# A change to a kernel

A Trainium2 kernel in raw Bass. Each change is traced through the code before it is run; then its result is given, and at the end why.

## The inputs

From the reference program:

~~~python
kernel_name = 'mk_flamingo_gated_d1_seqx_r8_e0e1d5'
~~~

The reference program's inputs, by name, type and shape:

~~~text
x: float32 [32, 64, 512]
ctx_4096: float32 [32, 64, 512]
g_xattn: float32 [1]
g_ffn: float32 [1]
L0_xattn_Wq: float32 [512, 512]
L0_xattn_bq: float32 [512]
L0_xattn_Wk: float32 [512, 512]
L0_xattn_bk: float32 [512]
L0_ffn_W_gate: float32 [512, 8]
L0_ffn_b_gate: float32 [8]
L0_ffn_W_e: float32 [8, 512, 512]
L0_ffn_b_e: float32 [8, 512]
~~~

## The kernel

This version passes the check below. Parts that the changes do not touch are left out, as marked.

~~~python
import concourse.bass as bass
from concourse import mybir
from contextlib import ExitStack
fp32 = mybir.dt.float32
fp32r = mybir.dt.float32r
fp16 = mybir.dt.float16
bf16 = mybir.dt.bfloat16
i32 = mybir.dt.int32
u32 = mybir.dt.uint32
ALU = mybir.AluOpType
ACT = mybir.ActivationFunctionType
AX = mybir.AxisListType
ds = bass.ds
P = 128
B, S, D = 32, 64, 512
E, TOPK = 8, 2
KC = D // P
N = B * S
TJ = 2
GT = TJ * P
GROUPS = N // GT
TILES = N // P
XR = 4
BLOCKS = (TOPK * N - E) // P + E
BU = 4
TURNS = (BLOCKS - 1) // BU
BW = BLOCKS + BLOCKS % 2
PIECES = E * KC
GP = PIECES // GROUPS
SCALE = float(D) ** -0.5
EPS = 1e-5
assert GROUPS % 2 == 0 and GP % 2 == 0 and BLOCKS > TURNS * BU
def gated_xattn_moe(nc, x, ctx_, g_x, g_f, Wq, bq, Wk, bk, Wg, bg, We, be, out):
# ... lines 34 to 37 left out
    h_dram = nc.dram_tensor("h_dram", [N, D], fp32, kind="Internal").ap()
    h_v = h_dram.rearrange("(g j p) d -> p g j d", j=TJ, p=P)
    ctx = ExitStack()
    with ctx:
        def sb_in(stack, name, shape, dt):
            return stack.enter_context(nc.sbuf_tensor(name, shape, dt))
        def sem(name):
            return ctx.enter_context(nc.semaphore(name))
        def sb(name, shape, dt):
            return sb_in(ctx, name, shape, dt)
        we_hi = sb("we_hi", [P, E * KC, D], fp32r)
        we_lo = sb("we_lo", [P, E * KC, D], fp32r)
        ident = sb("ident", [P, P], fp32)
        earlier = sb("earlier", [P, P], bf16)
# ... lines 52 to 58 stand in the diff
        half_neg = sb("half_neg", [P, TJ], fp32)
# ... lines 60 to 70 stand in the diff
        gate = sb("gate", [1, 1], fp32)
        add_at = sb("add_at", [P, BU], u32)
        expert_of = sb("expert_of", [1, BW], i32)
        s1 = ExitStack()
        x_sb = sb_in(s1, "x_sb", [P, XR, TJ, D], fp32)
        s0 = ExitStack()
# ... lines 77 to 83 stand in the diff
        gT = sb_in(s1, "gT", [P, KC, GT], fp32)
        cT = sb_in(s1, "cT", [P, TJ, KC, P], fp32)
        hT = sb_in(s1, "hT", [P, TJ, KC, P], fp32)
        c_sb = sb_in(s1, "c_sb", [P, 2, TJ, D], fp32)
        m_hi = sb_in(s1, "m_hi", [P, KC, D], fp32r)
        m_lo = sb_in(s1, "m_lo", [P, KC, D], fp32r)
        a_sb = sb_in(s1, "a_sb", [P, TJ, D], fp32)
        h_sb = sb_in(s1, "h_sb", [P, TJ, D], fp32)
        w_raw = sb_in(s1, "w_raw", [P, 2, D], fp32)
# ... lines 93 to 103 stand in the diff
        neg_peak = sb_in(s1, "neg_peak", [P, TJ], fp32)
        exp_sum = sb_in(s1, "exp_sum", [P, TJ], fp32)
        exp_inv = sb_in(s1, "exp_inv", [P, TJ], fp32)
        att_gain = sb_in(s1, "att_gain", [P, TJ], fp32)
        st1 = sb_in(s1, "st1", [P, TJ, 6], fp32)
        mv1 = sb_in(s1, "mv1", [P, TJ, 2], fp32)
        ve1 = sb_in(s1, "ve1", [P, TJ], fp32)
        rstd1 = sb_in(s1, "rstd1", [P, TJ], fp32)
        st2 = sb_in(s1, "st2", [P, TJ, 6], fp32)
        mv2 = sb_in(s1, "mv2", [P, TJ, 2], fp32)
        ve2 = sb_in(s1, "ve2", [P, TJ], fp32)
        rstd2 = sb_in(s1, "rstd2", [P, TJ], fp32)
        logit = sb_in(s1, "logit", [P, TJ, E], fp32)
        best = sb_in(s1, "best", [P, TJ, E], fp32)
        best_at = sb_in(s1, "best_at", [P, TJ, E], u32)
        best_f = sb_in(s1, "best_f", [P, TJ, TOPK], fp32)
        mask = sb_in(s1, "mask", [P, TJ, E], bf16)
        s1.close()
        s2 = ExitStack()
        be_sb = sb_in(s2, "be_sb", [P, E, D], fp32)
        in_slot = sb_in(s2, "in_slot", [P, TOPK * TILES, P], fp16)
        in_blk = sb_in(s2, "in_blk", [P, TOPK * TILES, BW], fp16)
        prod = sb_in(s2, "prod", [P, TILES, E], fp32)
        rank_of = sb_in(s2, "rank_of", [P, TOPK, TILES], fp32)
        first_of = sb_in(s2, "first_of", [P, TOPK, TILES], fp32)
        rank_i = sb_in(s2, "rank_i", [P, TOPK, TILES], i32)
        slot_i = sb_in(s2, "slot_i", [P, TOPK, TILES], i32)
        blk_i = sb_in(s2, "blk_i", [P, TOPK, TILES], i32)
        rank_blk = sb_in(s2, "rank_blk", [P, TOPK, TILES], fp32)
        count_i = sb_in(s2, "count_i", [P, E], i32)
        nblk_i = sb_in(s2, "nblk_i", [P, E], i32)
        nblk = sb_in(s2, "nblk", [P, E], fp32)
        blk_end = sb_in(s2, "blk_end", [P, E], fp32)
        blk_first = sb_in(s2, "blk_first", [P, E], fp32)
# ... lines 138 to 163 stand in the diff
        x_first = [sem(f"x_first{g}") for g in range(3)]
# ... lines 165 to 173 stand in the diff
        g_done = sem("g_done"); g_evac = sem("g_evac")
        scores_done = sem("scores_done"); peak_done = sem("peak_done"); neg_done = sem("neg_done")
        exp_done = sem("exp_done"); inv_done = sem("inv_done"); att_gain_done = sem("att_gain_done")
# ... lines 177 to 184 stand in the diff
        row_in = [sem(f"row_in{u}") for u in range(BU)]
        xT_done = sem("xT_done"); xT_hi_done = sem("xT_hi_done"); xT_lo_done = sem("xT_lo_done")
        y_done = sem("y_done"); y_biased = sem("y_biased"); y_ready = sem("y_ready"); added = sem("added")
        gather_known = sem("gather_known"); add_known = sem("add_known")
        block = ctx.enter_context(nc.Block())
        @block.sync
        def _(sp):
            sp.dma_start(wq_sb[:, :, :], Wq.rearrange("(p k) x -> p k x", p=P)).then_inc(proj_in, 16)
            sp.dma_start(wk_sb[:, :, :], Wk.rearrange("(p k) x -> p k x", p=P)).then_inc(proj_in, 16)
            sp.dma_start(x_sb[:, 0], x_v[:, 0]).then_inc(x_first[0], 16)
            sp.dma_start(bqk[:, 0, :], bq.rearrange("(p k) -> p k", p=P)).then_inc(bias_in, 16)
            sp.dma_start(bqk[:, 1, :], bk.rearrange("(p k) -> p k", p=P)).then_inc(bias_in, 16)
            sp.dma_start(x_sb[:, 1], x_v[:, 1]).then_inc(x_first[1], 16)
            sp.dma_start(c_sb[:, 0], c_v[:, 0]).then_inc(c_first, 16)
            sp.dma_start(gates[:, 0:1], g_x[None, :].to_broadcast([P, 1])).then_inc(small_in, 16)
            sp.dma_start(gates[:, 1:2], g_f[None, :].to_broadcast([P, 1])).then_inc(small_in, 16)
            sp.dma_start(bg_sb[:, :], bg[None, :].to_broadcast([P, E])).then_inc(small_in, 16)
            sp.dma_start(wg_sb[:, :, :], Wg.rearrange("(k p) e -> p k e", p=P)).then_inc(small_in, 16)
# ... lines 203 to 217 stand in the diff
                sp.wait_ge(pv_done, TJ * g + TJ)
# ... lines 219 to 241 stand in the diff
        @block.scalar
        def _(act):
            def load_w(n, buf):
                act.dma_start(w_raw[:, buf:buf + 1, :], we_v[:, ds(n, 1), :]).then_inc(w_in[buf], 16)
            def piece_hi(g, q, more):
                n = GP * g + q
                if more and (q or not isinstance(g, int) or g):
                    act.wait_ge(w_lo_done, n)
                    load_w(n + 1, (q + 1) % 2)
                act.wait_ge(w_in[q % 2], 16 * (GP // 2 * g + q // 2 + 1))
                nc.scalar.copy(we_hi[:, ds(n, 1), :], w_raw[:, q % 2:q % 2 + 1, :]).then_inc(w_hi_done, 1)
            load_w(0, 0)
            load_w(1, 1)
            act.wait_ge(small_in, 64)
            nc.scalar.activation(tanh_g[:, :], gates[:, :], ACT.Tanh).then_inc(tanh_done, 1)
            for c in range(KC):
                act.wait_ge(m_done, c + 1)
# ... lines 259 to 285 stand in the diff
                        e = nc.scalar.activation(p_sb[rr, j, r0:r0 + S], s_sb[rr, j], ACT.Exp,
# ... lines 287 to 303 stand in the diff
            group(GROUPS - 1, False, True)
            evac_h(GROUPS - 1)
            def block_hi(b, u):
                act.wait_ge(xT_done, b + 1)
                nc.scalar.copy(xT_hi[:, u], tbv[u]).then_inc(xT_hi_done, 1)
            with act.Fori(0, TURNS) as i:
                for u in range(BU):
                    block_hi(i * BU + u, u)
            for b in range(TURNS * BU, BLOCKS):
                block_hi(b, b % BU)
        @block.vector
        def _(dve):
# ... lines 316 to 319 left out
            nc.vector.memset(p_sb[:, :, :], 0.0).then_inc(const_done, 1)
            nc.vector.memset(ones8[:, :], 1.0)
            nc.vector.memset(taken[:, :], 0.0).then_inc(mask_step, 1)
            def stats1(q, g):
                for j in range(TJ):
                    nc.vector.bn_stats(st1[:, j], x_sb[:, ds(g % XR, 1), j]).then_inc(st1_step, 1)
                dve.drain()
                for j in range(TJ):
                    nc.vector.bn_aggr(mv1[:, j], st1[:, j]).then_inc(st1_step, 1)
                dve.wait_ge(st1_step, 5 * q + 4)
                nc.vector.tensor_scalar(ve1[:, :], mv1[:, :, 1], EPS, None, ALU.add).then_inc(st1_step, 1)
            def norm1(q, g, first):
                dve.wait_ge(rstd1_done, q + 1)
                for j in range(TJ):
                    if not first:
                        dve.wait_ge(aT_done, TJ * (q - 1) + j + 1)
                    nc.vector.tensor_scalar(a_sb[:, j], x_sb[:, ds(g % XR, 1), j], mv1[:, j, 0:1],
                                            rstd1[:, j:j + 1], ALU.subtract, ALU.mult).then_inc(a_ready, 1)
# ... lines 338 to 389 stand in the diff
                                            ALU.add, ALU.max, accum_out=peak[rr, j:j + 1]).then_inc(peak_done, 1)
# ... lines 391 to 438 stand in the diff
                    norm1(g + 2, g + 2, False)
# ... lines 440 to 457 stand in the diff
                    nc.vector.bn_stats(st2[:, j], x_sb[:, ds(g % XR, 1), j]).then_inc(st2_step, 1)
                dve.drain()
                for j in range(TJ):
# ... lines 461 to 483 stand in the diff
                if c:
                    after(2)
                nc.vector.tensor_tensor(prod[:, :, :], rank[:, :, :], chosen[:, c], ALU.mult).then_inc(route_step, 1)
                after(2 * c + 1)
                nc.vector.tensor_reduce(rank_of[:, c], prod[:, :, :], AX.X, ALU.add).then_inc(route_step, 1)
            after(4)
            nc.vector.tensor_copy(rank_i[:, :, :], rank_of[:, :, :]).then_inc(route_step, 1)
            after(5)
# ... lines 492 to 496 left out
            nc.vector.tensor_copy(slot_of[:, :, :], slot_i[:, :, :]).then_inc(route_step, 1)
            nc.vector.tensor_copy(rank_blk[:, :, :], blk_i[:, :, :]).then_inc(route_step, 1)
            dve.wait_ge(count_done, 1)
            nc.vector.tensor_scalar(count_i[:, :], cnt_ps, float(P - 1), None, ALU.add).then_inc(route_step, 1)
# ... lines 501 to 506 left out
            nc.vector.tensor_tensor_scan(blk_end[:, :], ones8[:, :], nblk[:, :], 0.0, ALU.mult,
                                         ALU.add).then_inc(route_step, 1)
            after(13)
            nc.vector.tensor_tensor(blk_first[:, :], blk_end[:, :], nblk[:, :], ALU.subtract).then_inc(route_step, 1)
            for c in range(TOPK):
                after(14 + 2 * c)
                nc.vector.tensor_tensor(prod[:, :, :], chosen[:, c], blk_first[:, None, :].to_broadcast([P, TILES, E]),
                                        ALU.mult).then_inc(route_step, 1)
                after(15 + 2 * c)
                nc.vector.tensor_reduce(first_of[:, c], prod[:, :, :], AX.X, ALU.add).then_inc(route_step, 1)
            after(18)
            nc.vector.tensor_tensor(blk_of[:, :, :], rank_blk[:, :, :], first_of[:, :, :],
                                    ALU.add).then_inc(route_step, 1)
            after(19)
            for c in range(TOPK):
                for t in range(TILES):
                    n = c * TILES + t
                    nc.vector.tensor_scalar(in_slot[:, n], iota_p[:, :], slot_of[:, c, t:t + 1], None,
                                            ALU.is_equal).then_inc(slot_hot, 1)
                    nc.vector.tensor_scalar(in_blk[:, n], iota_blk[:, :], blk_of[:, c, t:t + 1],
                                            token1[:, t:t + 1], ALU.is_equal, ALU.mult).then_inc(blk_hot, 1)
            nc.vector.tensor_tensor(past[:, :, :], iota_blk[0:1, :, None].to_broadcast([1, BW, E]),
                                    blk_end[0:1, None, :].to_broadcast([1, BW, E]), ALU.is_ge).then_inc(route_step, 1)
            after(20)
            nc.vector.tensor_reduce(n_past[:, :], past[:, :, :], AX.X, ALU.add).then_inc(route_step, 1)
# ... lines 532 to 535 left out
            nc.vector.tensor_scalar(gather_row[:, :], table_ps, -1.0, 0.0, ALU.add, ALU.max).then_inc(rows_known, 1)
            nc.vector.tensor_scalar(pad_at[:, :], table_ps, 0.0, pad_row[:, 0:1], ALU.is_equal,
                                    ALU.mult).then_inc(route_step, 1)
            after(22)
            nc.vector.scalar_tensor_tensor(add_row[:, :], table_ps, -1.0, pad_at[:, :], ALU.add,
                                           ALU.add).then_inc(rows_known, 1)
# ... lines 542 to 544 left out
            def block_lo(b, u):
                dve.wait_ge(xT_hi_done, b + 1)
                nc.vector.tensor_tensor(xT_lo[:, u], tbv[u], xT_hi[:, u].bitcast(fp32),
                                        ALU.subtract).then_inc(xT_lo_done, 1)
            def block_y(b, u, first):
                e = dve.value_load(expert_of[0:1, ds(b, 1)], min_val=0, max_val=E - 1)
                dve.wait_ge(y_done, b + 1)
                nc.vector.tensor_tensor(y_raw[:, u], yb[u][:, :], be_sb[:, ds(e, 1), :], ALU.add).then_inc(y_biased, 1)
# ... lines 553 to 555 left out
                nc.vector.tensor_scalar(y_sb[:, u], y_raw[:, u], 0.0, ffn_gain[:, 0:1], ALU.max,
                                        ALU.mult).then_inc(y_ready, 1)
# ... lines 558 to 570 left out
        def _(pool):
            def piece_lo(g, q):
                n = GP * g + q
                pool.wait_ge(w_hi_done, n + 1)
                nc.gpsimd.tensor_tensor(we_lo[:, ds(n, 1), :], w_raw[:, q % 2:q % 2 + 1, :],
                                        we_hi[:, ds(n, 1), :].bitcast(fp32), ALU.subtract).then_inc(w_lo_done, 1)
            def rstd(q, steps, var_eps, rstd_, done):
                pool.wait_ge(steps, 5 * q + 5)
                nc.gpsimd.tensor_tensor(rstd_[:, :], var_eps[:, :], half_neg[:, :], ALU.pow).then_inc(done, 1)
# ... lines 580 to 597 left out
            def group(g, ahead):
                if ahead:
                    rstd(g + 2, st1_step, ve1, rstd1, rstd1_done)
                for q in range(GP):
                    piece_lo(g, q)
                rstd(g, st2_step, ve2, rstd2, rstd2_done)
# ... lines 604 to 611 left out
            def add(b, u):
                pool.indirect_dma_start(out=out, out_offset=bass.IndirectOffsetOnAxis(ap=add_at[:, u:u + 1], axis=0),
                                        in_=y_sb[:, u, :], in_offset=None, compute_op=ALU.add).then_inc(added, 16)
# ... lines 615 to 618 left out
            pool.wait_ge(h_stored, 16 * GROUPS)
# ... lines 620 to 622 left out
            pool.wait_ge(x1_stored, 16 * GROUPS)
            pool.wait_ge(pad_stored, 16)
            def turn(b, u, first, more):
                v = (u + 1) % BU
                nc.gpsimd.tensor_copy(add_at[:, u:u + 1], add_row[:, ds(b, 1)]).then_inc(add_known, 1)
                if more:
                    pool.wait_ge(xT_done, b + 2)
                    nc.gpsimd.tensor_copy(gather_at[:, v:v + 1], gather_row[:, ds(b + BU + 1, 1)]).then_inc(gather_known, 1)
# ... lines 631 to 633 left out
                if not first:
                    pool.wait_ge(added, 16 * b)
                nc.gpsimd.tensor_tensor(gate[:, :], gate[:, :], gate[:, :], ALU.add)
                add(b, u)
# ... lines 638 to 645 left out
            with pool.Fori(1, TURNS - 1) as i:
# ... lines 647 to 652 left out
        def _(pe):
            def chunks4(dst, src, done, lane):
                for k in range(KC):
                    t = nc.tensor.transpose(dst[:, k * P:(k + 1) * P], src(k), ident[:, :])
                t.then_inc(done, 1)
            def product3(dst, k3, k_hi, k_lo, rhs_hi, rhs_lo):
                for k in range(k3):
                    nc.tensor.matmul(dst, k_hi(k), rhs_hi(k), start=(k == 0), stop=False)
                    nc.tensor.matmul(dst, k_hi(k), rhs_lo(k), start=False, stop=False)
                    last = nc.tensor.matmul(dst, k_lo(k), rhs_hi(k), start=False, stop=(k == k3 - 1))
                return last
            pe.wait_ge(proj_in, 32)
            for c in range(KC):
                for k in range(KC):
                    m = nc.tensor.matmul(m_ps[c][:, :], wq_sb[:, k, c * P:(c + 1) * P], wk_sb[:, k, :],
# ... lines 668 to 785 stand in the diff
                pe.wait_ge(blk_hot, n + 1)
                m = nc.tensor.matmul(table_ps, in_slot[:, n], in_blk[:, n], start=(n == 0), stop=(n == TOPK * TILES - 1))
            m.then_inc(table_done, 1)
            def transpose_rows(b, u, arrived):
                pe.wait_ge(row_in[u], arrived)
                chunks4(tb[u], lambda k: rows[:, u, k * P:(k + 1) * P], xT_done, u)
            def block_product(b, u, first):
                e = pe.value_load(expert_of[0:1, ds(b, 1)], min_val=0, max_val=E - 1)
                pe.wait_ge(xT_lo_done, b + 1)
                if not first:
                    pe.wait_ge(y_biased, b - BU + 1)
                product3(yb[u][:, :], KC, lambda k: xT_hi[:, u, k, :], lambda k: xT_lo[:, u, k, :],
                         lambda k: we_hi[:, ds(e * KC + k, 1), :], lambda k: we_lo[:, ds(e * KC + k, 1), :]).then_inc(y_done, 1)
# ... lines 799 to 804 left out
            with pe.Fori(1, TURNS) as i:
# ... lines 806 to 829 left out
~~~

## The check

Each version is built for the chip and then run in the instruction-level simulator with its race detector on. The run must end, and the outputs must be finite and agree with the reference within bounds. A version can fail by a data race, a semaphore race, a deadlock, NaN or inf, wrong values, a read of memory that it has not written, or a refusal by the build. The simulator fills memory that was never written with NaN and refuses most reads of bytes that still belong to an earlier tile. The race detector takes semaphore waits and drains, with what follows from them, as order. Queue order serves between TensorE's matmuls and transposes, except in the row-tile case below; on another engine it does not order a compute instruction's write after an earlier compute instruction's read, whatever the distance. It also counts as data races, when nothing orders them, two engines on one PSUM bank and 32-partition quadrant, reads included; two matmuls from different row tiles of one tiling mode into one bank and quadrant; and two Pool instructions in which different Q7 cores both read or both write the same 16 partitions, the cores being counted from each operand's start partition. A wait on an engine's compute instruction covers its earlier compute instructions. Most reads of SBUF or PSUM bytes last written under another tensor's name are refused, padding included.

## Change 1, to the kernel above

~~~diff
--- before.py
+++ after.py
@@ -52,7 +52,7 @@
         ones_b = sb("ones_b", [P, P], bf16)
         ones8 = sb("ones8", [P, E], fp32)
         iota_e = sb("iota_e", [P, E], fp32)
-        iota_p = sb("iota_p", [P, P], fp32)
+        iota_p = sb("iota_p", [P, P], fp16)
         iota_blk = sb("iota_blk", [P, BW], fp32)
         token1 = sb("token1", [P, TILES], fp32)
         pad_row = sb("pad_row", [P, 1], fp32)
@@ -60,11 +60,9 @@
         gates = sb("gates", [P, 2], fp32)
         tanh_g = sb("tanh_g", [P, 2], fp32)
         ffn_gain = sb("ffn_gain", [P, 1], fp32)
-        chosen = sb("chosen", [P, TOPK, TILES, E], fp32)
+        chosen = sb("chosen", [P, TOPK, TILES, E], bf16)
         rank = sb("rank", [P, TILES, E], fp32)
         taken = sb("taken", [P, E], bf16)
-        slot_of = sb("slot_of", [P, TOPK, TILES], fp32)
-        blk_of = sb("blk_of", [P, TOPK, TILES], fp32)
         gather_row = sb("gather_row", [P, BW], u32)
         add_row = sb("add_row", [P, BW], u32)
         gather_at = sb("gather_at", [P, BU], u32)
@@ -77,7 +75,7 @@
         wq_sb = sb_in(s0, "wq_sb", [P, KC, D], fp32)
         wk_sb = sb_in(s0, "wk_sb", [P, KC, D], fp32)
         bqk = sb_in(s0, "bqk", [P, 2, KC], fp32)
-        bq_rows = sb_in(s0, "bq_rows", [P, KC, P], fp32)
+        bk_rows = sb_in(s0, "bk_rows", [P, KC, P], fp32)
         s0.close()
         aT_hi = sb_in(s1, "aT_hi", [P, KC, GT], fp32r)
         aT_lo = sb_in(s1, "aT_lo", [P, KC, GT], fp32r)
@@ -93,11 +91,10 @@
         wg_sb = sb_in(s1, "wg_sb", [P, KC, E], fp32)
         bg_sb = sb_in(s1, "bg_sb", [P, E], fp32)
         w_vec = sb_in(s1, "w_vec", [P, KC], fp32)
-        u_vec = sb_in(s1, "u_vec", [P, KC, 2], fp32r)
+        u_rows = sb_in(s1, "u_rows", [P, D], fp32)
         bb = sb_in(s1, "bb", [P, 1], fp32)
         s_sb = sb_in(s1, "s_sb", [P, TJ, S], fp32)
         p_sb = sb_in(s1, "p_sb", [P, TJ, P], fp32)
-        pT_sb = sb_in(s1, "pT_sb", [P, TJ, P], fp32)
         row_sum = sb_in(s1, "row_sum", [P, TJ], fp32)
         row_term = sb_in(s1, "row_term", [P, TJ], fp32)
         peak = sb_in(s1, "peak", [P, TJ], fp32)
@@ -138,26 +135,27 @@
         past = sb_in(s2, "past", [1, BW, E], fp32)
         n_past = sb_in(s2, "n_past", [1, BW], fp32)
         pad_at = sb_in(s2, "pad_at", [P, BW], fp32)
+        slot_of = sb_in(s2, "slot_of", [P, TOPK, TILES], fp32)
+        blk_of = sb_in(s2, "blk_of", [P, TOPK, TILES], fp32)
         rows = sb_in(s2, "rows", [P, BU, D], fp32)
         xT_hi = sb_in(s2, "xT_hi", [P, BU, KC, P], fp32r)
         xT_lo = sb_in(s2, "xT_lo", [P, BU, KC, P], fp32r)
         y_raw = sb_in(s2, "y_raw", [P, BU, D], fp32)
         y_sb = sb_in(s2, "y_sb", [P, BU, D], fp32)
         s2.close()
-        tp = [ctx.enter_context(nc.psum_tensor(f"tp{i}", [P, D], fp32)) for i in range(2)]
+        tp = [ctx.enter_context(nc.psum_tensor(f"tp{i}", [P, D], fp32)) for i in range(3)]
         gb = [ctx.enter_context(nc.psum_tensor(f"gb{i}", [P, D], fp32)) for i in range(2)]
         sc = [ctx.enter_context(nc.psum_tensor(f"sc{i}", [P, D], fp32)) for i in range(2)]
-        pvb = ctx.enter_context(nc.psum_tensor("pvb", [P, D], fp32))
         mb = ctx.enter_context(nc.psum_tensor("mb", [P, D], fp32))
         m_ps = [gb[0], gb[1], sc[0], sc[1]]
-        w_ps, u_ps, bb_ps = mb[:, 0:KC], mb[:, KC:2 * KC], mb[:, 2 * KC:2 * KC + 1]
-        r_ps = mb[:, 16:16 + 2 * TJ].rearrange("p (j c) -> p j c", c=2)
+        w_ps, bb_ps, u_ps = mb[:, 0:KC], mb[:, KC:KC + 1], tp[2]
         l_ps = mb[:, 32:32 + TJ * E].rearrange("p (j e) -> p j e", e=E)
         rk_ps = mb[:, 64:64 + TJ * E].rearrange("p (j e) -> p j e", e=E)
         cnt_ps = mb[:, 96:96 + E]
-        table_ps = pvb[:, 0:BW]
-        tb = [tp[0], tp[1], mb, pvb]
+        table_ps = sc[0][:, 0:BW]
+        tb = [tp[0], tp[1], tp[2], mb]
         yb = [gb[0], gb[1], sc[0], sc[1]]
+        c_tp, a_tp, h_tp = (0, 1), (2, 0), (1, 2)
         tpv = [t[:, :].rearrange("p (k t) -> p k t", k=KC) for t in tp]
         tbv = [t[:, :].rearrange("p (k t) -> p k t", k=KC) for t in tb]
         proj_in = sem("proj_in"); bias_in = sem("bias_in"); small_in = sem("small_in")
@@ -165,9 +163,9 @@
         x_in = sem("x_in"); c_first = sem("c_first"); c_in = sem("c_in"); w_in = [sem(f"w_in{k}") for k in range(2)]; be_in = sem("be_in")
         x1_stored = sem("x1_stored"); h_stored = sem("h_stored"); pad_stored = sem("pad_stored")
         filled = sem("filled"); const_done = sem("const_done"); tanh_done = sem("tanh_done"); gain_done = sem("gain_done")
-        bq_spread = sem("bq_spread")
+        bk_spread = sem("bk_spread")
         m_done = sem("m_done"); vec_done = sem("vec_done"); m_hi_done = sem("m_hi_done"); m_lo_done = sem("m_lo_done")
-        vec_evac = sem("vec_evac"); u_hi_done = sem("u_hi_done")
+        vec_evac = sem("vec_evac")
         st1_step = sem("st1_step"); rstd1_done = sem("rstd1_done"); a_ready = sem("a_ready")
         aT_done = sem("aT_done"); aT_hi_done = sem("aT_hi_done"); aT_lo_done = sem("aT_lo_done")
         cT_done = sem("cT_done"); cT_evac = sem("cT_evac")
@@ -177,8 +175,8 @@
         pt_done = sem("pt_done"); pt_evac = sem("pt_evac"); pv_done = sem("pv_done"); x1_ready = sem("x1_ready")
         st2_step = sem("st2_step"); rstd2_done = sem("rstd2_done"); h_ready = sem("h_ready")
         hT_done = sem("hT_done"); hT_evac = sem("hT_evac"); logits_done = sem("logits_done"); mask_step = sem("mask_step")
-        mask_ready = sem("mask_ready"); misc_done = sem("misc_done"); row_summed = sem("row_summed")
-        misc_read = sem("misc_read")
+        mask_ready = sem("mask_ready"); ranks_done = sem("ranks_done"); row_summed = sem("row_summed")
+        ranks_read = sem("ranks_read"); terms_done = sem("terms_done"); logits_read = sem("logits_read")
         w_hi_done = sem("w_hi_done"); w_lo_done = sem("w_lo_done")
         count_done = sem("count_done"); route_step = sem("route_step"); slot_hot = sem("slot_hot"); blk_hot = sem("blk_hot")
         table_done = sem("table_done"); rows_known = sem("rows_known"); expert_known = sem("expert_known")
@@ -203,15 +201,16 @@
             sp.dma_start(x_sb[:, 2], x_v[:, 2]).then_inc(x_first[2], 16)
             sp.dma_start(c_sb[:, 1], c_v[:, 1]).then_inc(c_in, 16)
             sp.dma_start(x_sb[:, 3], x_v[:, 3]).then_inc(x_in, 16)
-            def store(g, first):
+            def store_x1(g):
                 sp.wait_ge(x1_ready, TJ * g + TJ)
                 sp.dma_start(out_v[:, ds(g, 1)], x_sb[:, ds(g % XR, 1)]).then_inc(x1_stored, 16)
+            def store_h(g, first):
                 sp.wait_ge(h_ready, TJ * g + TJ)
                 if not first:
                     sp.wait_ge(h_stored, 16 * g)
                 sp.dma_start(h_v[:, ds(g, 1)], h_sb[:, None]).then_inc(h_stored, 16)
+            def load_x(g):
                 sp.wait_ge(x1_stored, 16 * g + 16)
-            def load_x(g):
                 sp.wait_ge(x_in, 16 * g + 16)
                 sp.dma_start(x_sb[:, ds(g % XR, 1)], x_v[:, ds(g + XR, 1)]).then_inc(x_in, 16)
             def load_c(g, parity):
@@ -219,23 +218,23 @@
                 sp.wait_ge(c_in, 16 * g + 16)
                 sp.dma_start(c_sb[:, parity:parity + 1], c_v[:, ds(g + 2, 1)]).then_inc(c_in, 16)
             sp.dma_start(out[N:N + P, :], x.rearrange("b s d -> (b s) d")[0:P, :]).then_inc(pad_stored, 16)
-            store(0, True)
-            sp.wait_ge(pad_stored, 16)
-            load_c(0, 0)
-            load_x(0)
-            store(1, False)
-            load_c(1, 1)
-            load_x(1)
+            def group(g, parity, first):
+                store_x1(g)
+                load_c(g, parity)
+                store_h(g, first)
+                load_x(g)
+            group(0, 0, True)
+            group(1, 1, False)
             with sp.Fori(1, GROUPS // 2 - 2) as i:
                 for parity in range(2):
-                    g = 2 * i + parity
-                    store(g, False)
-                    load_c(g, parity)
-                    load_x(g)
+                    group(2 * i + parity, parity, False)
+            sp.wait_ge(pad_stored, 16)
             for g in range(GROUPS - XR, GROUPS):
-                store(g, False)
+                sp.wait_ge(x1_stored, 16 * g)
+                store_x1(g)
                 if g + 2 < GROUPS:
                     load_c(g, g % 2)
+                store_h(g, False)
             sp.wait_ge(h_ready, TILES)
             sp.dma_start(be_sb[:, :, :], be[None, :, :].to_broadcast([P, E, D])).then_inc(be_in, 16)
             sp.wait_ge(added, 16 * BLOCKS)
@@ -259,27 +258,26 @@
                 nc.scalar.copy(m_hi[:, c], m_ps[c][:, :]).then_inc(m_hi_done, 1)
             def evac_a(g, j):
                 act.wait_ge(aT_done, TJ * g + j + 1)
-                nc.scalar.copy(aT_hi[:, :, j * P:(j + 1) * P], tpv[j]).then_inc(aT_hi_done, 1)
-            def evac_g(g, pieces):
-                for c in range(KC):
-                    if pieces and c % 2 == 0:
-                        piece_hi(g - 1, 2 + c // 2, True)
-                    act.wait_ge(g_done, KC * g + c + 1)
-                    nc.scalar.activation(gT[:, c], gb[c % 2][:, 0:GT], ACT.Identity,
-                                         bias=w_vec[:, c:c + 1]).then_inc(g_evac, 1)
+                nc.scalar.copy(aT_hi[:, :, j * P:(j + 1) * P], tpv[a_tp[j]]).then_inc(aT_hi_done, 1)
+            def evac_g(g, c):
+                act.wait_ge(g_done, KC * g + c + 1)
+                nc.scalar.activation(gT[:, c], gb[c % 2][:, 0:GT], ACT.Identity,
+                                     bias=w_vec[:, c:c + 1]).then_inc(g_evac, 1)
             for j in range(TJ):
                 evac_a(0, j)
             act.wait_ge(vec_evac, 1)
-            evac_g(0, False)
+            for c in range(KC):
+                evac_g(0, c)
             act.wait_ge(const_done, 1)
             def group(g, first, last):
                 for j in range(TJ):
                     act.wait_ge(cT_done, TJ * g + j + 1)
-                    nc.scalar.copy(cT[:, j], tpv[j]).then_inc(cT_evac, 1)
-                for j in range(TJ):
-                    if not last:
+                    nc.scalar.copy(cT[:, j], tpv[c_tp[j]]).then_inc(cT_evac, 1)
+                if not last:
+                    for j in range(TJ):
                         evac_a(g + 1, j)
-                    piece_hi(g, j, True)
+                piece_hi(g, 0, True)
+                for j in range(TJ):
                     act.wait_ge(neg_done, TJ * g + j + 1)
                     for r0 in (0, S):
                         rr = slice(r0, r0 + S)
@@ -287,17 +285,21 @@
                                                  bias=neg_peak[rr, j:j + 1], scale=SCALE,
                                                  accum_out=exp_sum[rr, j:j + 1])
                     e.then_inc(exp_done, 1)
+                piece_hi(g, 1, True)
+                if not last:
+                    evac_g(g + 1, 0)
+                    evac_g(g + 1, 1)
                 if not first:
                     evac_h(g - 1)
+                piece_hi(g, 2, True)
                 if not last:
-                    evac_g(g + 1, True)
-                else:
-                    piece_hi(g, 2, True)
-                    piece_hi(g, 3, False)
+                    evac_g(g + 1, 2)
+                    evac_g(g + 1, 3)
+                piece_hi(g, 3, not last)
             def evac_h(g):
                 for j in range(TJ):
                     act.wait_ge(hT_done, TJ * g + j + 1)
-                    nc.scalar.copy(hT[:, j], tpv[j]).then_inc(hT_evac, 1)
+                    nc.scalar.copy(hT[:, j], tpv[h_tp[j]]).then_inc(hT_evac, 1)
             group(0, True, False)
             with act.Fori(1, GROUPS - 1) as g:
                 group(g, False, False)
@@ -338,52 +340,47 @@
             def lo_a(g, j):
                 dve.wait_ge(aT_hi_done, TJ * g + j + 1)
                 t = slice(j * P, (j + 1) * P)
-                nc.vector.tensor_tensor(aT_lo[:, :, t], tpv[j], aT_hi[:, :, t].bitcast(fp32),
+                nc.vector.tensor_tensor(aT_lo[:, :, t], tpv[a_tp[j]], aT_hi[:, :, t].bitcast(fp32),
                                         ALU.subtract).then_inc(aT_lo_done, 1)
-            def read_misc(g, ranks, rows_):
-                dve.wait_ge(misc_done, g + 1)
-                last = None
-                if ranks:
-                    last = nc.vector.tensor_copy(rank[:, ds(TJ * (g - 2), TJ), :], rk_ps)
-                if rows_:
-                    if last is not None:
-                        last.then_inc(row_summed, 1)
-                    nc.vector.tensor_reduce(row_sum[:, :], r_ps, AX.X, ALU.add).then_inc(misc_read, 1)
-                    dve.wait_ge(misc_read, g + 1)
-                    nc.vector.tensor_scalar(row_term[:, :], row_sum[:, :], bb[:, 0:1], None,
-                                            ALU.add).then_inc(row_summed, 1)
+            def row_terms(g, first):
+                if first:
+                    dve.wait_ge(a_ready, TJ)
                 else:
-                    last.then_inc(misc_read, 1)
+                    dve.drain()
+                for j in range(TJ):
+                    nc.vector.scalar_tensor_tensor(a_sb[:, j], a_sb[:, j], 1.0, u_rows[:, :], ALU.mult, ALU.mult,
+                                                   accum_out=row_sum[:, j:j + 1]).then_inc(row_summed, 1)
+                dve.wait_ge(row_summed, TJ * g + TJ)
+                nc.vector.tensor_scalar(row_term[:, :], row_sum[:, :], bb[:, 0:1], None, ALU.add).then_inc(terms_done, 1)
+            def read_ranks(g):
+                dve.wait_ge(ranks_done, g + 1)
+                nc.vector.tensor_copy(rank[:, ds(TJ * g, TJ), :], rk_ps).then_inc(ranks_read, 1)
             dve.wait_ge(x_first[0], 16)
             stats1(0, 0)
             norm1(0, 0, True)
             dve.wait_ge(bias_in, 32)
-            nc.vector.tensor_copy(bq_rows[:, :, :], bqk[:, 0, :, None].to_broadcast([P, KC, P])).then_inc(bq_spread, 1)
+            nc.vector.tensor_copy(bk_rows[:, :, :], bqk[:, 1, :, None].to_broadcast([P, KC, P])).then_inc(bk_spread, 1)
             for c in range(KC):
                 dve.wait_ge(m_hi_done, c + 1)
                 nc.vector.tensor_tensor(m_lo[:, c], m_ps[c][:, :], m_hi[:, c].bitcast(fp32),
                                         ALU.subtract).then_inc(m_lo_done, 1)
             dve.wait_ge(vec_done, 1)
-            nc.vector.tensor_copy(u_vec[:, :, 0:1], u_ps[:, :, None]).then_inc(u_hi_done, 1)
             nc.vector.tensor_copy(bb[:, :], bb_ps)
-            nc.vector.tensor_copy(w_vec[:, :], w_ps)
-            dve.wait_ge(u_hi_done, 1)
-            nc.vector.tensor_tensor(u_vec[:, :, 1:2], u_ps[:, :, None], u_vec[:, :, 0:1].bitcast(fp32),
-                                    ALU.subtract).then_inc(vec_evac, 1)
+            nc.vector.tensor_copy(u_rows[:, :], u_ps[:, :])
+            nc.vector.tensor_copy(w_vec[:, :], w_ps).then_inc(vec_evac, 1)
             for j in range(TJ):
                 lo_a(0, j)
             dve.wait_ge(x_first[1], 16)
             stats1(1, 1)
+            dve.wait_ge(vec_evac, 1)
+            row_terms(0, True)
             norm1(1, 1, False)
             dve.wait_ge(tanh_done, 1)
             nc.vector.tensor_scalar(ffn_gain[:, :], tanh_g[:, 1:2], 1.0 / TOPK, None, ALU.mult).then_inc(gain_done, 1)
-            read_misc(0, False, True)
-            def row_terms_in(g, first):
-                return 1 if first else 2 * g
-            def soft(g, j, first):
+            def soft(g, j):
                 dve.wait_ge(scores_done, TJ * g + j + 1)
                 if j == 0:
-                    dve.wait_ge(row_summed, 1 if first else 2 * g)
+                    dve.wait_ge(terms_done, g + 1)
                 for r0 in (0, S):
                     rr = slice(r0, r0 + S)
                     nc.vector.tensor_scalar(s_sb[rr, j], sc[j][rr, r0:r0 + S], row_term[rr, j:j + 1], None,
@@ -391,48 +388,58 @@
                 dve.wait_ge(peak_done, 2 * (TJ * g + j + 1))
                 nc.vector.tensor_scalar(neg_peak[:, j:j + 1], peak[:, j:j + 1], -SCALE, None,
                                         ALU.mult).then_inc(neg_done, 1)
-            MS = 10
+            MS = 9
             def masks(g):
                 b0 = MS * g + 1
                 dve.wait_ge(logits_done, g + 1)
                 nc.vector.tensor_tensor(logit[:, :, :], l_ps, bg_sb[:, None, :].to_broadcast([P, TJ, E]),
-                                        ALU.add).then_inc(mask_step, 1)
+                                        ALU.add).then_inc(logits_read, 1)
                 dve.drain()
                 for j in range(TJ):
                     nc.vector.max(best[:, j], logit[:, j]).then_inc(mask_step, 1)
                 dve.drain()
                 for j in range(TJ):
                     nc.vector.max_index(best_at[:, j], best[:, j], logit[:, j]).then_inc(mask_step, 1)
+                dve.wait_ge(mask_step, b0 + 4)
+                nc.vector.tensor_copy(best_f[:, :, :], best_at[:, :, 0:TOPK]).then_inc(mask_step, 1)
                 dve.wait_ge(mask_step, b0 + 5)
-                nc.vector.tensor_copy(best_f[:, :, :], best_at[:, :, 0:TOPK]).then_inc(mask_step, 1)
-                dve.wait_ge(mask_step, b0 + 6)
                 for c in range(TOPK):
                     nc.vector.tensor_tensor(chosen[:, c, ds(TJ * g, TJ), :],
                                             iota_e[:, None, :].to_broadcast([P, TJ, E]),
                                             best_f[:, :, c:c + 1].to_broadcast([P, TJ, E]),
                                             ALU.is_equal).then_inc(mask_step, 1)
-                dve.wait_ge(mask_step, b0 + 8)
+                dve.wait_ge(mask_step, b0 + 7)
                 nc.vector.tensor_tensor(mask[:, :, :], chosen[:, 0, ds(TJ * g, TJ), :], chosen[:, 1, ds(TJ * g, TJ), :],
                                         ALU.add).then_inc(mask_ready, 1)
             def taken_more(g):
                 b0 = MS * g + 1
                 nc.vector.tensor_tensor(taken[:, :], taken[:, :], mask[:, 0], ALU.add).then_inc(mask_step, 1)
-                dve.wait_ge(mask_step, b0 + 9)
+                dve.wait_ge(mask_step, b0 + 8)
                 nc.vector.tensor_tensor(taken[:, :], taken[:, :], mask[:, 1], ALU.add).then_inc(mask_step, 1)
-            def group(g, first, last, second_last):
-                for j in range(TJ):
-                    if not last:
+            def norm2(g, first):
+                dve.wait_ge(rstd2_done, g + 1)
+                if not first:
+                    dve.wait_ge(hT_done, TJ * g)
+                    dve.wait_ge(h_stored, 16 * g)
+                for j in range(TJ):
+                    nc.vector.tensor_scalar(h_sb[:, j], x_sb[:, ds(g % XR, 1), j], mv2[:, j, 0:1],
+                                            rstd2[:, j:j + 1], ALU.subtract, ALU.mult).then_inc(h_ready, 1)
+            def group(g, first, last, ahead, second=False):
+                if not last:
+                    for j in range(TJ):
                         lo_a(g + 1, j)
-                    soft(g, j, first)
-                ahead = not (last or second_last)
+                for j in range(TJ):
+                    soft(g, j)
+                if not first:
+                    norm2(g - 1, second)
                 if ahead:
                     if first:
                         dve.wait_ge(x_first[2], 16)
                     else:
                         dve.wait_ge(x_in, 16 * g)
                     stats1(g + 2, g + 2)
-                if not first:
-                    masks(g - 1)
+                if not last:
+                    row_terms(g + 1, False)
                 dve.wait_ge(exp_done, TJ * g + TJ)
                 nc.vector.reciprocal(exp_inv[:, :], exp_sum[:, :]).then_inc(inv_done, 1)
                 if ahead:
@@ -440,18 +447,17 @@
                 dve.wait_ge(inv_done, g + 1)
                 nc.vector.tensor_scalar(att_gain[:, :], exp_inv[:, :], tanh_g[:, 0:1], None,
                                         ALU.mult).then_inc(att_gain_done, 1)
-                if not (first and last):
-                    read_misc(g + 1, not first, not last)
-                if not first:
+                if not first:
+                    masks(g - 1)
+                    read_ranks(g - 1)
                     taken_more(g - 1)
                 for j in range(TJ):
                     dve.wait_ge(pt_done, TJ * g + j + 1)
-                    nc.vector.tensor_copy(pT_sb[:, j], sc[j][:, P:2 * P]).then_inc(pt_evac, 1)
+                    nc.vector.tensor_copy(p_sb[:, j], sc[j][:, P:2 * P]).then_inc(pt_evac, 1)
                 dve.wait_ge(att_gain_done, g + 1)
-                xg = x_sb[:, ds(g % XR, 1)]
                 for j in range(TJ):
                     dve.wait_ge(pv_done, TJ * g + j + 1)
-                    nc.vector.scalar_tensor_tensor(x_sb[:, ds(g % XR, 1), j], pvb[:, :], att_gain[:, j:j + 1],
+                    nc.vector.scalar_tensor_tensor(x_sb[:, ds(g % XR, 1), j], sc[j][:, :], att_gain[:, j:j + 1],
                                                    x_sb[:, ds(g % XR, 1), j], ALU.mult, ALU.add).then_inc(x1_ready, 1)
                 dve.drain()
                 for j in range(TJ):
@@ -461,23 +467,17 @@
                     nc.vector.bn_aggr(mv2[:, j], st2[:, j]).then_inc(st2_step, 1)
                 dve.wait_ge(st2_step, 5 * g + 4)
                 nc.vector.tensor_scalar(ve2[:, :], mv2[:, :, 1], EPS, None, ALU.add).then_inc(st2_step, 1)
-                dve.wait_ge(rstd2_done, g + 1)
-                if not first:
-                    dve.wait_ge(hT_done, TJ * g)
-                    dve.wait_ge(h_stored, 16 * g)
-                for j in range(TJ):
-                    nc.vector.tensor_scalar(h_sb[:, j], x_sb[:, ds(g % XR, 1), j], mv2[:, j, 0:1],
-                                            rstd2[:, j:j + 1], ALU.subtract, ALU.mult).then_inc(h_ready, 1)
-            group(0, True, False, False)
-            with dve.Fori(1, GROUPS - 2) as g:
-                group(g, False, False, False)
-            group(GROUPS - 2, False, False, True)
+            group(0, True, False, True)
+            group(1, False, False, True, second=True)
+            with dve.Fori(2, GROUPS - 2) as g:
+                group(g, False, False, True)
+            group(GROUPS - 2, False, False, False)
             group(GROUPS - 1, False, True, False)
+            norm2(GROUPS - 1, False)
             masks(GROUPS - 1)
-            read_misc(GROUPS + 1, True, False)
+            read_ranks(GROUPS - 1)
             taken_more(GROUPS - 1)
-            dve.wait_ge(misc_read, GROUPS + 2)
-            step = 0
+            dve.wait_ge(ranks_read, GROUPS)
             def after(n):
                 dve.wait_ge(route_step, n)
             for c in range(TOPK):
@@ -668,118 +668,107 @@
                                          start=(k == 0), stop=(k == KC - 1))
                 m.then_inc(m_done, 1)
             pe.wait_ge(bias_in, 32)
-            for dst, w, b in ((w_ps, wk_sb, 0), (u_ps, wq_sb, 1)):
-                for c in range(KC):
-                    for k in range(KC):
-                        nc.tensor.matmul(dst[:, c:c + 1], w[:, k, c * P:(c + 1) * P], bqk[:, b, k:k + 1],
-                                         start=(k == 0), stop=(k == KC - 1))
-            pe.wait_ge(bq_spread, 1)
+            for c in range(KC):
+                for k in range(KC):
+                    nc.tensor.matmul(w_ps[:, c:c + 1], wk_sb[:, k, c * P:(c + 1) * P], bqk[:, 0, k:k + 1],
+                                     start=(k == 0), stop=(k == KC - 1))
+            pe.wait_ge(bk_spread, 1)
             for k in range(KC):
-                m = nc.tensor.matmul(bb_ps, bq_rows[:, k, :], bqk[:, 1, k:k + 1], start=(k == 0), stop=(k == KC - 1))
+                nc.tensor.matmul(bb_ps, bk_rows[:, k, :], bqk[:, 0, k:k + 1], start=(k == 0), stop=(k == KC - 1))
+            for k in range(KC):
+                m = nc.tensor.matmul(u_ps[:, :], bk_rows[:, k, :], wq_sb[:, k, :], start=(k == 0), stop=(k == KC - 1))
             m.then_inc(vec_done, 1)
             def transpose_a(g, j):
                 pe.wait_ge(a_ready, TJ * g + j + 1)
-                chunks4(tp[j], lambda k: a_sb[:, j, k * P:(k + 1) * P], aT_done, j)
+                chunks4(tp[a_tp[j]], lambda k: a_sb[:, j, k * P:(k + 1) * P], aT_done, j)
             def product_g(g, c, first):
                 if not first or c >= 2:
                     pe.wait_ge(g_evac, KC * g + c - 1)
                 cc = slice(c * P, (c + 1) * P)
                 product3(gb[c % 2][:, 0:GT], KC, lambda k: m_hi[:, k, cc], lambda k: m_lo[:, k, cc],
                          lambda k: aT_hi[:, k, :], lambda k: aT_lo[:, k, :]).then_inc(g_done, 1)
-            def row_terms(first):
-                for j in range(TJ):
-                    t = slice(j * P, (j + 1) * P)
-                    for k in range(KC):
-                        nc.tensor.matmul(r_ps[:, j], aT_hi[:, k, t], u_vec[:, k, :], start=(k == 0), stop=False)
-                        m = nc.tensor.matmul(r_ps[:, j], aT_lo[:, k, t], u_vec[:, k, :], start=False, stop=(k == KC - 1))
-                return m
             pe.wait_ge(const_done, 2)
+            pe.wait_ge(vec_evac, 1)
             for j in range(TJ):
                 transpose_a(0, j)
             pe.wait_ge(m_lo_done, KC)
             pe.wait_ge(aT_lo_done, TJ)
             for c in range(KC):
                 product_g(0, c, True)
-            pe.wait_ge(vec_evac, 1)
-            row_terms(True).then_inc(misc_done, 1)
-            def transpose_h(g, waits):
+            def transpose_h(g):
                 for j in range(TJ):
                     pe.wait_ge(h_ready, TJ * g + j + 1)
-                    waits(j)
-                    chunks4(tp[j], lambda k: h_sb[:, j, k * P:(k + 1) * P], hT_done, j)
-            def logits(g):
+                    chunks4(tp[h_tp[j]], lambda k: h_sb[:, j, k * P:(k + 1) * P], hT_done, j)
+            def logits(g, first):
                 pe.wait_ge(hT_evac, TJ * g + TJ)
-                pe.wait_ge(misc_read, g + 2)
+                if not first:
+                    pe.wait_ge(ranks_read, g)
                 for j in range(TJ):
                     for k in range(KC):
                         m = nc.tensor.matmul(l_ps[:, j], hT[:, j, k, :], wg_sb[:, k, :], start=(k == 0), stop=(k == KC - 1))
                 m.then_inc(logits_done, 1)
             def ranks(g):
                 pe.wait_ge(mask_ready, g + 1)
+                pe.wait_ge(logits_read, g + 1)
                 nc.tensor.matmul(rk_ps[:, 0], earlier[:, :], mask[:, 0], start=True, stop=False)
                 m = nc.tensor.matmul(rk_ps[:, 0], ones_b[:, :], taken[:, :], start=False, stop=True)
                 nc.tensor.matmul(rk_ps[:, 1], earlier[:, :], mask[:, 1], start=True, stop=False)
                 nc.tensor.matmul(rk_ps[:, 1], ones_b[:, :], mask[:, 0], start=False, stop=False)
                 return nc.tensor.matmul(rk_ps[:, 1], ones_b[:, :], taken[:, :], start=False, stop=True)
-            def group(g, parity, first, last):
+            def group(g, parity, first, last, second=False):
                 if first:
                     pe.wait_ge(c_first, 16)
                 else:
                     pe.wait_ge(c_in, 16 * g)
                 for j in range(TJ):
-                    chunks4(tp[j], lambda k: c_sb[:, parity, j, k * P:(k + 1) * P], cT_done, j)
+                    chunks4(tp[c_tp[j]], lambda k: c_sb[:, parity, j, k * P:(k + 1) * P], cT_done, j)
+                if not last:
+                    for j in range(TJ):
+                        if j == 1:
+                            pe.wait_ge(cT_evac, TJ * g + 1)
+                        transpose_a(g + 1, j)
+                pe.wait_ge(g_evac, KC * g + KC)
                 for j in range(TJ):
                     pe.wait_ge(cT_evac, TJ * g + j + 1)
-                    if not last:
-                        transpose_a(g + 1, j)
-                    pe.wait_ge(g_evac, KC * g + KC)
                     if not first:
-                        pe.wait_ge(pt_evac, TJ * (g - 1) + j + 1)
+                        pe.wait_ge(x1_ready, TJ * (g - 1) + j + 1)
                     for k in range(KC):
                         m = nc.tensor.matmul(sc[j][:, 0:P], gT[:, k, j * P:(j + 1) * P], cT[:, j, k, :],
                                              start=(k == 0), stop=(k == KC - 1))
                     m.then_inc(scores_done, 1)
-                if not first:
-                    if last:
-                        transpose_h(g - 1, lambda j: None)
-                    else:
-                        transpose_h(g - 1, lambda j: pe.wait_ge(aT_lo_done, TJ * (g + 1) + j + 1))
                 if not last:
                     pe.wait_ge(aT_lo_done, TJ * (g + 1) + TJ)
                     product_g(g + 1, 0, False)
                     product_g(g + 1, 1, False)
                 if not first:
-                    logits(g - 1)
+                    transpose_h(g - 1)
                 if not last:
                     product_g(g + 1, 2, False)
+                if not first:
+                    logits(g - 1, second)
+                if not last:
                     product_g(g + 1, 3, False)
-                done = None
-                if not first:
-                    done = ranks(g - 1)
-                if not last:
-                    if first:
-                        pe.wait_ge(misc_read, 1)
-                    done = row_terms(False)
-                done.then_inc(misc_done, 1)
                 for j in range(TJ):
                     pe.wait_ge(exp_done, TJ * g + j + 1)
                     nc.tensor.transpose(sc[j][:, P:2 * P], p_sb[:, j], ident[:, :]).then_inc(pt_done, 1)
+                if not first:
+                    ranks(g - 1).then_inc(ranks_done, 1)
                 for j in range(TJ):
                     pe.wait_ge(pt_evac, TJ * g + j + 1)
-                    if j or not first:
-                        pe.wait_ge(x1_ready, TJ * g + j)
-                    nc.tensor.matmul(pvb[:, :], pT_sb[:, j], c_sb[:, parity, j, :], start=True, stop=True).then_inc(pv_done, 1)
+                    nc.tensor.matmul(sc[j][:, :], p_sb[:, j], c_sb[:, parity, j, :], start=True, stop=True).then_inc(pv_done, 1)
             pe.wait_ge(small_in, 64)
             group(0, 0, True, False)
-            with pe.Fori(0, GROUPS // 2 - 1) as i:
-                for parity in (1, 0):
-                    group(2 * i + (2 - parity), parity, False, False)
+            group(1, 1, False, False, second=True)
+            with pe.Fori(1, GROUPS // 2 - 1) as i:
+                for parity in range(2):
+                    group(2 * i + parity, parity, False, False)
+            group(GROUPS - 2, 0, False, False)
             group(GROUPS - 1, 1, False, True)
-            transpose_h(GROUPS - 1, lambda j: None)
-            logits(GROUPS - 1)
-            ranks(GROUPS - 1).then_inc(misc_done, 1)
-            pe.wait_ge(misc_read, GROUPS + 2)
-            pe.wait_ge(mask_step, 10 * GROUPS + 1)
+            transpose_h(GROUPS - 1)
+            logits(GROUPS - 1, False)
+            ranks(GROUPS - 1).then_inc(ranks_done, 1)
+            pe.wait_ge(ranks_read, GROUPS)
+            pe.wait_ge(mask_step, 9 * GROUPS + 1)
             nc.tensor.matmul(cnt_ps, ones_b[:, :], taken[:, :], start=True, stop=True).then_inc(count_done, 1)
             for n in range(TOPK * TILES):
                 pe.wait_ge(slot_hot, n + 1)
~~~

### Trace

1. Hunks in order.
- `iota_p` becomes fp16 and `chosen` becomes bf16. `slot_of` and `blk_of` move from the kernel-wide stack to s2.
- `bq_rows` becomes `bk_rows`, `u_vec` becomes `u_rows`, and `pT_sb` goes.
- PSUM: a third `tp` bank replaces `pvb`. The tuples `c_tp`, `a_tp`, `h_tp` name banks, and `table_ps` moves to `sc[0]`.
- Semaphores: `misc_*` becomes `ranks_done`, `ranks_read`, `terms_done`, `logits_read`.
- SP: `store` splits into `store_x1` and `store_h`, and the `x1_stored` wait moves into `load_x`. The `pad_stored` wait moves, and the last loop changes.
- ACT: evacuations are reordered around the expert pieces.
- DVE: row terms are formed by multiply with accumulate, `norm2` runs one group later, and MS becomes 9.
- PE: `row_terms` is removed, u is formed in rows, probabilities use `p_sb`, and the PV product goes to `sc[j]`.

2. Sizes: N=2048, GROUPS=8, TILES=16, XR=4. SP runs groups 0 and 1, then `Fori(1, 2)` gives 2 and 3, and the last loop gives 4 to 7.

3. dtypes. `iota_p` holds 0..127 and `chosen` holds 0 or 1, exact in fp16 and bf16. `mask` was already bf16. The line that fills `iota_p` is left out.

4. Setup PSUM. Does `transpose_a(0, 0)` into `tp[2]` hit DVE's read of `u_ps`? PE has `pe.wait_ge(vec_evac, 1)` first, and that increment sits on the last of the three copies, so the read is covered. `row_terms(0, True)` reads `u_rows` and `bb` after its own `vec_evac` wait. It overwrites `a_sb`, which PE transposes read. `lo_a(0, j)` already waited for `aT_hi_done`, which follows `aT_done`, so these reads are over.

5. Bank rotation in PE group g. c uses tp0 and tp1; a uses tp2 and tp0; h uses tp1 and tp2.
- a j=1 into tp0 waits `cT_evac` TJ*g+1.
- h j=0 into tp1 comes after `cT_evac` TJ*g+2.
- h j=1 into tp2 comes after `aT_lo_done` TJ*(g+1)+2. In the last group that count was met in group 6.
- The next c into tp1, and the next a into tp2, come after the `hT_evac` wait in `logits`.
Each reuse has its reader waited for.

6. `sc[j]`. Scores at g wait `x1_ready` TJ*(g-1)+j+1, so DVE has read the previous PV product. The p transpose waits `exp_done`, which follows DVE's scores read. PV waits `pt_evac`. `p_sb` is overwritten by its transpose. It is block diagonal, so the off-diagonal zeros from the memset remain. Exp at g+1 waits `neg_done`, then scores, then `x1_ready`, then PV, so PE's read is over.

7. The `mb` bank. `ranks(g)` waits `logits_read` g+1, and `logits(g)` waits `ranks_read` g. PE and DVE therefore take turns. `cnt_ps` is written after `ranks_read` 8.

8. Counts on `mask_step`: the memset gives 1. Each group adds 2 (max), 2 (max_index), 1 (copy), 2 (chosen) and 2 (taken), which is 9. The waits b0+4, b0+5, b0+7 and b0+8 agree. The end is 73 = 9*8+1. `terms_done` g+1 at `soft(g)` is met: `row_terms(0)` in setup, `row_terms(g+1)` in group g.

9. Deadlock over the later `norm2`? PE group g needs `h_ready` 2g for `transpose_h(g-1)`. DVE gives it after `soft(g)`, which needs only the scores PE issued earlier. `rstd2_done` g comes from Pool group g-1, whose pieces need ACT `piece_hi(g-1, 3)`; ACT issues that in group g-1. ACT's `evac_g(g+1, 0)` needs `product_g(g+1, 0)`, which PE issues before `transpose_h`. No cycle appears.

10. SP, first trips. g=0: `store_x1(0)`, `load_c`, `store_h(0)` after `h_ready` 2, then `load_x(0)` waits `x1_stored` 16 and `x_in` 16 before writing slot 0. `h_ready` 2 covers `norm2(0)`'s read of the slot. Middle, g=3: `x1_stored` 64 before slot 3 is rewritten. DVE `stats1(4)` at g=2 waits `x_in` 32, which is `load_x(0)`. It holds.

11. SP, last loop. Each trip begins `sp.wait_ge(x1_stored, 16 * g)`: 64, 80, 96, 112. At g=7 the wait is for 112, which covers the stores through group 6. `store_x1(7)` then issues the DMA reading `x_sb[:, 3]`, and it brings 128. `store_h(7)` waits `h_ready` 16 and `h_stored` 112. No line on SP waits for `x1_stored` 128 afterwards.

12. What comes next on SP? `sp.wait_ge(h_ready, TILES)` and then `sp.dma_start(be_sb[:, :, :], ...)`. Do these bytes meet `x_sb`? `x_sb` is the first tensor of s1: 4*2*512*4 = 16384 bytes per partition. s1 is closed, and `be_sb`, first in s2, takes the same start: 8*512*4 = 16384 bytes. Slot 3 of `x_sb`, bytes 12288 to 16383, is experts 6 and 7 of `be_sb`. So the bias load writes the bytes that the final x1 store reads.

13. Could another chain order them? `h_ready` 16 is DVE's `norm2(7)`, which waits `rstd2_done` 8, `hT_done` 14 and `h_stored` 112. `h_stored` 112 is `store_h(6)`, issued before `store_x1(7)`. None contains completion of `store_x1(7)`. Pool's `pool.wait_ge(x1_stored, 16 * GROUPS)` orders Pool only, and SP has no wait on Pool before the bias load. The Trainium skill's DMA page says the completion semaphore is the ordering an author has, and the same queue does not replace it. In the old code `store` ended with `sp.wait_ge(x1_stored, 16 * g + 16)`, which gave 128 at g=7. That wait now lives only in `load_x`, which groups 4 to 7 do not call. This one stays open.

14. Remaining places. `in_slot` and later s2 tensors overlie `aT_hi` and its neighbours, whose PE readers are finished through `ranks_done`. The `pad_stored` wait guards rows N and up of `out`, which no x1 store touches. `table_ps` in `sc[0]` follows `x1_ready` through the later chain.

15. Weighing. The PSUM rotation, counts and queue dependencies close. The bias load into `be_sb` against the in-flight final x1 store out of `x_sb[:, 3]` has no order on any schedule. A race detector that takes only waits as order should report a read and a write of the same SBUF bytes. The forecast is a data race, met near the end of phase one.

Verdict before the run: it fails with a data race (chance of passing: 7 in 100).

### Result

The version passed the check.

## Why change 1 passed

A near version failed with a data race:

~~~text
RaceCondition: Single-core race (core 0)
WRITE(x_sb) without proper synchronization with prior op READ(x_sb) which is DVE instruction #60, but this WRITE is only synchronized with DVE instructions through #59. The current op is SDMA packets on HWDGE queue of SP (qSPDynamicHW) engines 0,1,2,3,4,5,6,7,8,9,10,11,12,13,14,15 (#17 on engine 0).
Prior Instruction I-519 : DVE BNStats out=[dt.float32@st2_set:[[12, 128], [1, 6]]] in=[dt.float32@x_sb_set:[[4096, 128], [1, 512]]]  update:S[st2_step]++1
[cut]
~~~

From that version to this one:

~~~diff
--- before.py
+++ after.py
@@ -222,6 +222,6 @@
                 store_x1(g)
                 load_c(g, parity)
+                store_h(g, first)
                 load_x(g)
-                store_h(g, first)
             group(0, 0, True)
             group(1, 1, False)
~~~

The easiest break is the refill of an `x_sb` slot. `load_x(g)` overwrites slot `g % XR`, which DVE still reads in the st2 `bn_stats` after `x1_ready` and again in `norm2(g)`, now one group later. `x1_ready` stops before those reads, and `x1_stored` only shows that the output DMA is finished.

What orders the write is `store_h(g, first)` before `load_x(g)`: its `sp.wait_ge(h_ready, TJ * g + TJ)` waits for `norm2(g)`, and a wait on an engine's compute instruction covers its earlier compute instructions. The near version had `load_x(g)` first. Its message names a BNStats with `update:S[st2_step]++1` as DVE #60 while SP's write is ordered only through #59, likely the second `x1_ready` instruction. The old `store` also waited for `h_ready` before `load_x`.

No deadlock follows: DVE group 2 needs `x_in` 32, from `load_x(0)`, which needs `h_ready` 2 from group 1.

The load into `be_sb` over `x_sb` slot 3 has no wait on `x1_stored` 128. It is a write after a read, both on SP's queue and both 128 partitions wide. By the DMA page each should use the same 16 engines split alike, and on one engine's queue an earlier descriptor has finished reading when a later one completes. That the checker uses this rule is likely; only the pass shows it.

On a chip. No chip run of this version is shown, and a pass in the simulator leaves that open.

The trace in hindsight. Step 13 went wrong. It took "the same queue does not replace it" as covering every pair. The page's warning is for a DMA that reads what an earlier one wrote, and the same passage says the earlier descriptor is guaranteed to have finished reading. Here the earlier `sp.dma_start(out_v[:, ds(g, 1)], x_sb[:, ds(g % XR, 1)])` only reads those SBUF bytes, and `be_sb` is written later from the same `sp` queue with the same 128 partitions.

Step 12's byte sums (16384 for each tensor, slot 3 at 12288 to 16383) and step 11's counts (112 waited, 128 reached) are right. Step 15's "no order on any schedule" is false with step 13. The removed `x1_stored` wait for group 7 was not needed for this pair.

Step 10 found the right `h_ready` wait, but named only `norm2(0)`'s read. The st2 `bn_stats` read, the one reported in the near version, also had to be closed there.

To carry over. When a change moves an input reload past a store, find the last engine read of that slot and the wait that covers it. For two DMAs on one queue, separate a write after a read, split alike over the engines, from a read after a write before calling a race.
